# Smooth pass set-up: splitting the gathered own rows into XS and T on the Activation engine, and the order of the head-column copy

A Trainium2 kernel in raw Bass, reviewed for correctness before it was run.

## The reference

~~~python
import numpy as np
import jax
import jax.numpy as jnp
def _softmax(x, axis=-1):
    return jax.nn.softmax(x, axis=axis)
def _gelu(x):
    return jax.nn.gelu(x, approximate=True)
def _silu(x):
    return jax.nn.silu(x)
def _sigmoid(x):
    return jax.nn.sigmoid(x)
def _layernorm(x, axis=-1, eps=1e-05):
    m = jnp.mean(x, axis=axis, keepdims=True)
    v = jnp.var(x, axis=axis, keepdims=True)
    return (x - m) / jnp.sqrt(v + eps)
def _scatter_add(tgt, idx, src, axis=0):
    return tgt.at[idx].add(src)
def _segment_sum(src, seg, n):
    return jax.ops.segment_sum(src, seg, n)
kernel_name = 'mk_gnn_resnorm_d4_gnn_r64_7ea764'
def setup_inputs(seed: int=0):
    np.random.seed(seed)
    _w = jnp.asarray
    def _rec_inputs():
        import jax
        import jax.numpy as jnp
        _gk = jax.random.key(seed)
        x = -0.0001006 + 1 * jax.random.normal(jax.random.fold_in(_gk, 1), (50000, 96), jnp.float32)
        src = jax.random.randint(jax.random.fold_in(_gk, 2), (25000,), 0, 50000, jnp.int32)
        dst = jax.random.randint(jax.random.fold_in(_gk, 3), (25000,), 0, 50000, jnp.int32)
        _o = jnp.argsort(dst, stable=True)
        src = src[_o]
        dst = dst[_o]
        edge_attr_17 = jax.random.uniform(jax.random.fold_in(_gk, 11), (25000, 17), jnp.float32, 0.0, 1)
        return (x, src, dst, edge_attr_17)
    x, src, dst, edge_attr_17 = _rec_inputs()
    def _L0_gnn_setup():
        import jax, jax.numpy as jnp
        import numpy as np
        N = 50000
        E = 12500
        D = 96
        ED = 17
        key = jax.random.key(seed)
        ks = jax.random.split(key, 12)
        x = jax.random.normal(ks[0], (N, D), dtype=jnp.float32)
        edge_index = jax.random.randint(ks[1], (2, E), 0, N, dtype=jnp.int64)
        edge_attr = jax.random.uniform(ks[2], (E, ED), dtype=jnp.float32)
        s = 1.0 / np.sqrt(ED)
        W1 = jax.random.uniform(ks[3], (D, ED), jnp.float32, -s, s)
        b1 = jax.random.uniform(ks[4], (D,), jnp.float32, -s, s)
        s = 1.0 / np.sqrt(D)
        W2 = jax.random.uniform(ks[5], (D, D), jnp.float32, -s, s)
        b2 = jax.random.uniform(ks[6], (D,), jnp.float32, -s, s)
        Ws = jax.random.uniform(ks[7], (D, D), jnp.float32, -s, s)
        bs = jax.random.uniform(ks[8], (D,), jnp.float32, -s, s)
        Wn = jax.random.uniform(ks[9], (D, D), jnp.float32, -s, s)
        bn = jax.random.uniform(ks[10], (D,), jnp.float32, -s, s)
        return {'x': x, 'edge_index': edge_index, 'edge_attr': edge_attr, 'W1': W1, 'b1': b1, 'W2': W2, 'b2': b2, 'Ws': Ws, 'bs': bs, 'Wn': Wn, 'bn': bn}
    _L0_gnn_all = _L0_gnn_setup()
    _L0_gnn_in = {k: v for k, v in _L0_gnn_all.items() if k in ('W1', 'b1', 'W2', 'b2', 'Ws', 'bs', 'Wn', 'bn')}
    del _L0_gnn_all
    def _L1_gnn_setup():
        import jax, jax.numpy as jnp
        import numpy as np
        K = 10
        ALPHA = 0.1
        BETA = 0.9
        N_NODES = 50000
        N_EDGES = 12500
        D_FEAT = 96
        key = jax.random.key(seed)
        k1, k2, k3 = jax.random.split(key, 3)
        x = jax.random.normal(k1, (N_NODES, D_FEAT), dtype=jnp.float32)
        row = jax.random.randint(k2, (N_EDGES,), 0, N_NODES, dtype=jnp.int64)
        col = jax.random.randint(k3, (N_EDGES,), 0, N_NODES, dtype=jnp.int64)
        edge_index = jnp.stack([row, col], axis=0)
        return {'x': x, 'edge_index': edge_index}
    _L1_gnn_all = _L1_gnn_setup()
    _L1_gnn_in = {k: v for k, v in _L1_gnn_all.items() if k in ()}
    del _L1_gnn_all
    def _L2_gnn_setup():
        import jax, jax.numpy as jnp
        import numpy as np
        K = 16
        ALPHA = 0.1
        key = jax.random.key(seed)
        k1, k2 = jax.random.split(key)
        N, E, D = (50000, 12500, 96)
        x = jax.random.normal(k1, (N, D), dtype=jnp.float32)
        edge_index = jax.random.randint(k2, (2, E), 0, N, dtype=jnp.int64)
        return {'x': x, 'edge_index': edge_index}
    _L2_gnn_all = _L2_gnn_setup()
    _L2_gnn_in = {k: v for k, v in _L2_gnn_all.items() if k in ()}
    del _L2_gnn_all
    def _L3_gnn_setup():
        import jax, jax.numpy as jnp
        import numpy as np
        N_NODES = 50000
        def gcn_conv(x, src, dst, W, b):
            n = x.shape[0]
            ew = jnp.ones(src.shape[0], dtype=x.dtype)
            deg = jax.ops.segment_sum(ew, dst, num_segments=n)
            dinv = jnp.where(deg > 0, jax.lax.rsqrt(deg), 0.0).astype(x.dtype)
            norm = dinv[src] * dinv[dst]
            xw = x @ W
            msg = xw[src] * norm[:, None]
            out = jax.ops.segment_sum(msg, dst, num_segments=n)
            return out + b
        def prelu(x, a):
            return jnp.where(x > 0, x, a * x)
        key = jax.random.key(seed)
        k1, k2, k3, k4 = jax.random.split(key, 4)
        in_dim = z_dim = 96
        n_edges = 12500
        x = jax.random.normal(k1, (N_NODES, in_dim), dtype=jnp.float32)
        edge_index = jax.random.randint(k2, (2, n_edges), 0, N_NODES, dtype=jnp.int32)
        s1 = 1.0 / np.sqrt(in_dim)
        W1 = jax.random.uniform(k3, (in_dim, z_dim), jnp.float32, -s1, s1)
        W2 = jax.random.uniform(k4, (z_dim, z_dim), jnp.float32, -s1, s1)
        b1 = jnp.zeros((z_dim,), jnp.float32)
        b2 = jnp.zeros((z_dim,), jnp.float32)
        prelu_a = jnp.full((z_dim,), 0.25, jnp.float32)
        return {'x': x, 'edge_index': edge_index, 'W1': W1, 'b1': b1, 'W2': W2, 'b2': b2, 'prelu_a': prelu_a}
    _L3_gnn_all = _L3_gnn_setup()
    _L3_gnn_in = {k: v for k, v in _L3_gnn_all.items() if k in ('W1', 'b1', 'W2', 'b2', 'prelu_a')}
    del _L3_gnn_all
    return {'x': x, 'src': src, 'dst': dst, 'edge_attr_17': edge_attr_17, 'L0_gnn_W1': _L0_gnn_in['W1'], 'L0_gnn_b1': _L0_gnn_in['b1'], 'L0_gnn_W2': _L0_gnn_in['W2'], 'L0_gnn_b2': _L0_gnn_in['b2'], 'L0_gnn_Ws': _L0_gnn_in['Ws'], 'L0_gnn_bs': _L0_gnn_in['bs'], 'L0_gnn_Wn': _L0_gnn_in['Wn'], 'L0_gnn_bn': _L0_gnn_in['bn'], 'L3_gnn_W1': _L3_gnn_in['W1'], 'L3_gnn_b1': _L3_gnn_in['b1'], 'L3_gnn_W2': _L3_gnn_in['W2'], 'L3_gnn_b2': _L3_gnn_in['b2'], 'L3_gnn_prelu_a': _L3_gnn_in['prelu_a']}
def reference(x, src, dst, edge_attr_17, L0_gnn_W1, L0_gnn_b1, L0_gnn_W2, L0_gnn_b2, L0_gnn_Ws, L0_gnn_bs, L0_gnn_Wn, L0_gnn_bn, L3_gnn_W1, L3_gnn_b1, L3_gnn_W2, L3_gnn_b2, L3_gnn_prelu_a):
    import jax
    import jax.numpy as jnp
    def _L0_gnn_ref(x, edge_index, edge_attr, W1, b1, W2, b2, Ws, bs, Wn, bn):
        import jax, jax.numpy as jnp
        import numpy as np
        N = 50000
        E = 12500
        D = 96
        ED = 17
        src, dst = (edge_index[0], edge_index[1])
        h = jax.nn.relu(edge_attr @ W1.T + b1)
        w = h @ W2.T + b2
        msg = w * x[src]
        agg = jax.ops.segment_sum(msg, dst, num_segments=x.shape[0])
        return jax.nn.relu(x @ Ws.T + bs + agg @ Wn.T + bn)
    def _L1_gnn_ref(x, edge_index):
        import jax, jax.numpy as jnp
        import numpy as np
        K = 10
        ALPHA = 0.1
        BETA = 0.9
        N_NODES = 50000
        N_EDGES = 12500
        D_FEAT = 96
        n = x.shape[0]
        row, col = (edge_index[0], edge_index[1])
        ones = jnp.ones((edge_index.shape[1],), dtype=x.dtype)
        deg_row = jnp.maximum(jax.ops.segment_sum(ones, row, num_segments=n), 1.0)
        deg_col = jnp.maximum(jax.ops.segment_sum(ones, col, num_segments=n), 1.0)
        w = jax.lax.rsqrt(deg_row[row] * deg_col[col])
        def spmm(feat):
            msg = feat[col] * w[:, None]
            return jax.ops.segment_sum(msg, row, num_segments=n)
        h = x
        out = h
        for _ in range(K):
            out = spmm(out) * BETA + h * ALPHA
        theta = BETA ** K + ALPHA * sum((BETA ** i for i in range(K)))
        return out / jnp.asarray(theta, dtype=x.dtype)
    def _L2_gnn_ref(x, edge_index):
        import jax, jax.numpy as jnp
        import numpy as np
        K = 16
        ALPHA = 0.1
        N = x.shape[0]
        loop = jnp.arange(N, dtype=edge_index.dtype)
        row = jnp.concatenate([edge_index[0], loop])
        col = jnp.concatenate([edge_index[1], loop])
        deg = jax.ops.segment_sum(jnp.ones_like(col, dtype=x.dtype), col, num_segments=N)
        deg_inv_sqrt = jnp.where(deg > 0, jax.lax.rsqrt(jnp.maximum(deg, 1e-30)), 0.0)
        norm = (deg_inv_sqrt[row] * deg_inv_sqrt[col])[:, None]
        h = x
        for _ in range(K):
            h_neighbors = jax.ops.segment_sum(norm * h[row], col, num_segments=N)
            h = (1.0 - ALPHA) * h_neighbors + ALPHA * x
        return h
    def _L3_gnn_ref(x, edge_index, W1, b1, W2, b2, prelu_a):
        import jax, jax.numpy as jnp
        import numpy as np
        N_NODES = 50000
        def gcn_conv(x, src, dst, W, b):
            n = x.shape[0]
            ew = jnp.ones(src.shape[0], dtype=x.dtype)
            deg = jax.ops.segment_sum(ew, dst, num_segments=n)
            dinv = jnp.where(deg > 0, jax.lax.rsqrt(deg), 0.0).astype(x.dtype)
            norm = dinv[src] * dinv[dst]
            xw = x @ W
            msg = xw[src] * norm[:, None]
            out = jax.ops.segment_sum(msg, dst, num_segments=n)
            return out + b
        def prelu(x, a):
            return jnp.where(x > 0, x, a * x)
        n = x.shape[0]
        loop = jnp.arange(n, dtype=edge_index.dtype)
        src = jnp.concatenate([edge_index[0], loop])
        dst = jnp.concatenate([edge_index[1], loop])
        h = prelu(gcn_conv(x, src, dst, W1, b1), prelu_a)
        h = prelu(gcn_conv(h, src, dst, W2, b2), prelu_a)
        return h
    edge_index = jnp.stack([src, dst])
    x = _layernorm(x + _L0_gnn_ref(x, edge_index, edge_attr_17, L0_gnn_W1, L0_gnn_b1, L0_gnn_W2, L0_gnn_b2, L0_gnn_Ws, L0_gnn_bs, L0_gnn_Wn, L0_gnn_bn), axis=-1)
    x = _layernorm(x + _L1_gnn_ref(x, edge_index), axis=-1)
    x = _layernorm(x + _L2_gnn_ref(x, edge_index), axis=-1)
    x = _layernorm(x + _L3_gnn_ref(x, edge_index, L3_gnn_W1, L3_gnn_b1, L3_gnn_W2, L3_gnn_b2, L3_gnn_prelu_a), axis=-1)
    return x
_drawn_inputs = setup_inputs
def setup_inputs(seed=0):
    import zlib
    import numpy as np
    out = dict(_drawn_inputs(seed))
    spreads = {'L3_gnn_b1': (0.0, 0.1), 'L3_gnn_b2': (0.0, 0.1), 'L3_gnn_prelu_a': (0.25, 0.6)}
    factors = {'edge_attr_17': 4.752, 'L0_gnn_b1': 5.387, 'L0_gnn_b2': 4.652}
    for name, (base, spread) in spreads.items():
        noise = np.random.default_rng([zlib.crc32(name.encode()), seed]).standard_normal(out[name].shape)
        drawn = base * np.exp(spread * noise) if base else spread * noise
        out[name] = jnp.asarray(drawn.astype(out[name].dtype))
    for name, factor in factors.items():
        out[name] = (out[name] * factor).astype(out[name].dtype)
    return out
~~~

## The kernel before

This version failed with a data race:

~~~text
RaceCondition: Single-core race (core 0)
READ(XS) without proper synchronization with prior op WRITE(XS) which is Activation instruction #7656, but this READ is only synchronized with Activation instructions through #7655.
Prior Instruction I-63020 : ACT Activation wait:S[slot_filled0]>=1696 out=[dt.float32@XS_set:[[18912, 128], [1, 96]]] in=[dt.float32@T_set:[[18912, 128], [1, 96]], 0, dt.float32@root_d_set:[[196, 128], [1, 1]], 0] func=ActivationFunctionType.Copy 
Current Instruction I-63607 : ACT Activation out=[dt.float32@XS_set+18816:[[18912, 128], [1, 96]]] in=[dt.float32@XS_set:[[18912, 128], [1, 96]], 0, 1, 0] func=ActivationFunctionType.Copy  update:S[own_split]++1
~~~

Parts that the change does not touch are left out, as marked.

~~~python
from contextlib import ExitStack
import concourse.bass as bass
import numpy as np
from concourse import mybir
fp32 = mybir.dt.float32
bf16 = mybir.dt.bfloat16
i32 = mybir.dt.int32
ALU = mybir.AluOpType
ACT = mybir.ActivationFunctionType
AXX = mybir.AxisListType.X
N, E, D, ED = 50000, 25000, 96, 17
P = 128
NT = -(-E // P)
PL = E // NT
REST = E - PL * NT
U = 4
NI = NT // U
CH = NT // 2
PAD = 65000.0
BIG = 1 << 20
TROWS = P * NT
TR = TROWS + P
LO = 256
HP = 98
NODES = HP * 2 * LO
MAGIC = 12582912.0
MF = 8
F_IN, F_OUT, F_SSTART, F_PD, F_L1 = range(5)
R_KEY, R_COL, R_CE, R_L1, R_CR, R_IC, R_OWN = range(7)
UG = 4
NGP = NT // UG
RG = 7
RO = 4
RA = 4
NT1 = NT + 1
LAG = 2
SLOTS = 44
OWN = 22
LOT, LOTS, LOT_AT = 22, 9, 7
EPS = 1e-5
GD = UG * D
NP_ = 125
NJ = N // NP_
ZROWS = LO
ZJ = 25
K1, K2 = 10, 16
BETA = 0.9
THETA = BETA ** K1 + 0.1 * sum(BETA ** i for i in range(K1))
KAP = 1.0 + 0.1 / THETA
ROOTS = {
# ... lines 51 to 68 left out
class Tail:
    def __init__(self, prog, s, name, period, count, rows, h1_rows, out_rows, parts, tiles):
# ... lines 71 to 73 left out
        def tmp(n, shape):
            return s.enter_context(nc.sbuf_tensor(f"tail_{name}_{n}", shape, fp32))
# ... lines 76 to 158 left out
    def transpose(self, pe, n):
        R = self.parts
# ... lines 161 to 215 left out
    def join(self, pe, n):
        R = self.parts
# ... lines 218 to 261 left out
    def normal(self, act, n):
        R = self.parts
# ... lines 264 to 271 left out
class Program:
# ... lines 273 to 281 left out
    def sem(self, name):
        return self.ctx.enter_context(self.nc.semaphore(name))
    def local(self, name):
        handle = self.nc.alloc_semaphore(name=name)
        self.locals.append(handle)
        return handle
    def retire(self):
        for handle in self.locals:
            self.nc.release_semaphore(handle)
# ... lines 291 to 301 left out
    def dram(self, name, shape, dt=fp32):
        return self.nc.dram_tensor(name, shape, dt).ap()
    def build(self):
        nc, ctx = self.nc, self.ctx
        def sb(name, shape, dt=fp32):
            return ctx.enter_context(nc.sbuf_tensor(name, shape, dt))
        self.bank = [ctx.enter_context(nc.psum_tensor(f"bank{b}", [P, 512], fp32)) for b in range(8)]
# ... lines 309 to 344 left out
        with ExitStack() as s:
            def tmp(name, shape, dt=fp32):
                return s.enter_context(nc.sbuf_tensor(name, shape, dt))
            self.upper = tmp("upper", [P, P])
            with ExitStack() as s2:
                def tmp2(name, shape, dt=fp32):
                    return s2.enter_context(nc.sbuf_tensor(name, shape, dt))
# ... lines 352 to 373 left out
            with ExitStack() as s3:
                self.G = s3.enter_context(nc.sbuf_tensor("G1", [P, RG * GD], fp32))
                self.O = s3.enter_context(nc.sbuf_tensor("O1", [P, RO * GD], fp32))
# ... lines 377 to 403 left out
    def load_edges(self):
        nc, i = self.nc, self.i
        with ExitStack() as s:
            def tmp(name, shape, dt=fp32):
                return s.enter_context(nc.sbuf_tensor(name, shape, dt))
# ... lines 409 to 516 left out
    def count_edges(self):
        nc = self.nc
        with ExitStack() as s:
            def tmp(name, shape, dt=fp32):
                return s.enter_context(nc.sbuf_tensor(name, shape, dt))
# ... lines 522 to 543 left out
            rows_in = [self.shared(f"count_rows{b}", True) for b in range(2)]
            onehot, ohts, product, snapped, rounded, split, looked, nears, fars = (
                self.shared(f"count_{n}") for n in ("onehot", "ohts", "product", "snapped", "rounded", "split",
                                                    "looked", "nears", "fars"))
            block = s.enter_context(nc.Block())
# ... lines 549 to 556 left out
            def _(pool):
# ... lines 558 to 569 left out
                def body(n, b):
                    for u in range(U):
# ... lines 572 to 574 left out
                        nc.gpsimd.tensor_sub(fine[u % 2][:, :], snap[u % 2][:, :], coarse[u % 2][:, :]
                                             ).then_inc(split.sem, 1)
                steps(pool, body)
            @block.sync
# ... lines 579 to 653 left out
            def _(pe):
# ... lines 655 to 666 left out
                def lookup(t, u, b):
                    pe.wait_ge(split.sem, split.at + t + 1)
                    if not (isinstance(t, int) and t < 2):
                        pe.wait_ge(fars.sem, fars.at + t - 1)
# ... lines 671 to 692 left out
            def _(act):
                act.wait_ge(zeroed, 2)
                def body(n, b):
                    for u in range(U):
                        act.wait_ge(product.sem, product.at + n * U + u)
                        if not (isinstance(n, int) and n * U + u < 2):
                            act.wait_ge(split.sem, split.at + n * U + (u - 1))
                        nc.scalar.activation(snap[u % 2][:, :], hist[0], ACT.Copy).then_inc(snapped.sem, 1)
                        act.wait_ge(snapped.sem, snapped.at + n * U + (u + 1))
# ... lines 702 to 707 left out
    def node_records(self):
        nc = self.nc
        with ExitStack() as s:
            def tmp(name, shape, dt=fp32):
                return s.enter_context(nc.sbuf_tensor(name, shape, dt))
            M = 2 * LO
# ... lines 714 to 781 left out
    def prepare(self):
        nc, i = self.nc, self.i
        T, XS = self.T, self.XS
        with ExitStack() as s:
            def tmp(name, shape, dt=fp32):
                return s.enter_context(nc.sbuf_tensor(name, shape, dt))
# ... lines 788 to 796 left out
            XR, XA = 4, 2
            X = [tmp(f"prep_x{k}", [NP_, GD]) for k in range(XR)]
            A = [tmp(f"prep_a{k}", [NP_, GD]) for k in range(XA)]
# ... lines 800 to 805 left out
            S = {n: self.local(f"prep_{n}") for n in (
# ... lines 807 to 814 left out
            JN = NJ // U
# ... lines 816 to 1223 left out
    def load_records(self):
        nc = self.nc
        with ExitStack() as s:
            def tmp(name, shape, dt=fp32):
                return s.enter_context(nc.sbuf_tensor(name, shape, dt))
# ... lines 1229 to 1284 left out
    def passes(self, name, mode):
        nc, i = self.nc, self.i
        K = {"power": K1, "smooth": K2}.get(mode, 1)
# ... lines 1288 to 1302 left out
         turned, copied, product, active) = (sig[n] for n in names)
        stored = [self.shared(f"pass_stored{r}", True) for r in range(RO)]
        hstored = self.shared("pass_hstored", True)
        ended = self.shared("pass_ended", True)
        sent = self.shared("pass_sent", pool_dma=True)
        filled = self.filled
        G, O, T, XS, hval, headw, tail = self.G, self.O, self.T, self.XS, self.hval, self.headw, self.tail
        hsum, carry_in = (self.bank[0][:, k * D:(k + 1) * D] for k in range(2))
        uses = NGP // RG
        stores = -(-NGP // RO)
        updates = (K - 1) * NGP
        def group(x, g, of=None):
            r = g if of is None else g % of
            return x[:, r * GD:(r + 1) * GD]
        def cols(x, g):
            return group(x, g) if g < NGP else x[:, NT * D:NT1 * D]
        def size(g):
            return UG if g < NGP else 1
        def slot_of(t):
            return t % (RG * UG)
        def cell(x, t, of):
            return x[:, t % of * D:(t % of + 1) * D]
        def bank_of(p, g):
            return self.bank[1 + (p * NGP + g) % RA]
        def sum_of(p, t):
            return bank_of(p, t // UG)[:, t % UG * D:(t % UG + 1) * D]
        def groups_before(r, n):
            return len(range(r, n, RO))
        with ExitStack() as s:
            def tmp(n, shape, dt=fp32):
                return s.enter_context(nc.sbuf_tensor(f"{name}_{n}", shape, dt))
            if smooth:
                hown, hx = tmp("hown", [P, D])[:, :], tmp("hx", [P, D])[:, :]
                split = self.sem("own_split")
            if power:
                own_landed, own_copied = self.sem("own_landed"), self.sem("own_copied")
            if conv:
                Z, zt, H = ([tmp(f"{n}{k}", sh) for k in range(2)] for n, sh in (("z", [P, GD]), ("zt", [D + 1, U * P]),
                                                                               ("h", [P, GD])))
                zones, weight = self.sem(f"{name}_ones"), self.v1 if mode == "conv1" else self.v2
            if not conv or out_rows:
                stat, mv = tmp("stat", [P, UG * 6]), tmp("mv", [P, UG * 2])
                mean = [tmp(f"mean{k}", [P, UG]) for k in range(2)]
                s1, o1, s2, o2 = ([tmp(f"{n}{k}", [P, UG]) for k in range(2)] for n in ("s1", "o1", "s2", "o2"))
            tails = None
            if power:
                tails = Tail(self, s, "d", 4, NJ // U, self.x3d, None, self.out, NP_, NJ)
            if smooth:
                tails = Tail(self, s, "c", 5, NGP + 1, self.x3t[TR:2 * TR, :], self.h1t[TR:2 * TR, :], self.outc, P, NT)
                lots = [tmp(f"lot{k}", [P, LOT * D]) for k in range(1)]
                lot_in, lot_out = self.sem("lot_in"), self.sem("lot_out")
            block = s.enter_context(nc.Block())
            def background(kind, eng, p, g):
                if tails and 1 <= g <= SLOTS:
                    tails.turn(kind, eng, p * SLOTS + g - 1)
            def gathered(p, t):
                return filled[slot_of(t)].at + 16 * ((p + smooth) * uses + t // (RG * UG) + 1)
            def own_there(t):
                return filled[slot_of(t)].at + 16 * (t // (RG * UG) + 1)
            def landed(p, g):
                return scanned.at + p * NT + min((g + 1) * UG + 1, NT)
            def send(pool, g):
                pool.wait_ge(normed.sem, normed.at + g + 1)
                for t in range(g * UG, min((g + 1) * UG, NT1)):
                    nc.gpsimd.indirect_dma_start(
                        out=self.out, out_offset=bass.IndirectOffsetOnAxis(ap=self.tgt_d[:, t:t + 1], axis=0),
                        in_=T[:, t * D:(t + 1) * D], in_offset=None, bounds_check=N - 1, oob_is_err=False,
                    ).then_inc(sent.sem, 16)
            @block.gpsimd
            def _(pool):
                self.start(pool)
                if smooth:
                    for t in range(NT):
                        nc.gpsimd.indirect_dma_start(
                            out=T[:, t * D:(t + 1) * D], out_offset=None, in_=first,
                            in_offset=bass.IndirectOffsetOnAxis(ap=self.own2[:, t:t + 1], axis=0),
                        ).then_inc(filled[slot_of(t)].sem, 16)
                        if t >= (RG - 1) * UG:
                            pool.wait_ge(filled[slot_of(t - (RG - 1) * UG)].sem, own_there(t - (RG - 1) * UG))
                for p in range(K):
                    index = later[(p + 1) % 2] if p else index0
                    if p:
                        if power:
                            for t in range((p - 1) * OWN, min(p * OWN, NT)):
                                nc.gpsimd.indirect_dma_start(
                                    out=XS[:, t * D:(t + 1) * D], out_offset=None, in_=self.x1t,
                                    in_offset=bass.IndirectOffsetOnAxis(ap=self.own1[:, t:t + 1], axis=0),
                                ).then_inc(own_landed, 16)
                        if smooth and p - LOT_AT in range(LOTS):
                            k = p - LOT_AT
                            pool.wait_ge(lot_in, 16 * (k + 1 + (k == LOTS - 1)))
                            for t in range(k * LOT, min((k + 1) * LOT, NT1)):
                                nc.gpsimd.indirect_dma_start(
                                    out=self.out, out_offset=bass.IndirectOffsetOnAxis(ap=self.tgt_s[:, t:t + 1], axis=0),
                                    in_=lots[0][:, (t - k * LOT) * D:(t - k * LOT + 1) * D], in_offset=None,
                                    bounds_check=N - 1, oob_is_err=False).then_inc(lot_out, 16)
                        for r in range(RO):
                            pool.wait_ge(stored[r].sem, stored[r].at + 16 * p * groups_before(r, NGP))
                        pool.wait_ge(hstored.sem, hstored.at + 16 * p)
                    for g in range(NGP):
                        if p or g >= RG:
                            pool.wait_ge(used.sem, used.at + p * NT + (g - RG + 1) * UG)
                        for t in range(g * UG, (g + 1) * UG):
                            if smooth and p == 0 and g < RG:
                                pool.wait_ge(filled[slot_of(t)].sem, own_there(NT - RG * UG + t))
                            nc.gpsimd.indirect_dma_start(
                                out=cell(G, t, RG * UG), out_offset=None,
                                in_=tables[0:table_at + (2 - p % 2) * TR, :] if p else first,
                                in_offset=bass.IndirectOffsetOnAxis(ap=index[:, t:t + 1], axis=0),
                            ).then_inc(filled[slot_of(t)].sem, 16)
                        if out_rows and g >= LAG:
                            send(pool, g - LAG)
                if out_rows:
                    for g in range(NGP - LAG, NGP + 1):
                        send(pool, g)
                    pool.wait_ge(sent.sem, sent.at + 16 * NT1)
                if smooth:
                    pool.wait_ge(lot_out, 16 * NT1)
            @block.scalar
            def _(act):
                a = nc.scalar
                def prepare(t):
                    act.wait_ge(filled[slot_of(t)].sem, gathered(0, t))
                    slot = cell(G, t, RG * UG)
                    a.activation(slot, slot, ACT.Copy, scale=before[:, t:t + 1]).then_inc(scaled.sem, 1)
                def pass_on(p, g):
                    q = p * NGP + g
                    act.wait_ge(stored[g % RO].sem, stored[g % RO].at
                                + 16 * (p * groups_before(g % RO, NGP) + groups_before(g % RO, g)))
                    if smooth:
                        act.wait_ge(summed.sem, summed.at + q + 1)
                    else:
                        act.wait_ge(scanned.sem, landed(p, g))
                    for t in range(g * UG, (g + 1) * UG):
                        last = a.activation(cell(O, t, RO * UG), sum_of(p, t), ACT.Copy, scale=coef[:, t:t + 1])
                    last.then_inc(made.sem, 1)
                    by = self.kcoef if power else coef
                    for t in range(g * UG, (g + 1) * UG):
                        last = a.activation(sum_of(p, t), sum_of(p, t), ACT.Copy, scale=by[:, t:t + 1])
                    last.then_inc(kept.sem, 1)
                def weigh(g):
                    p = K - 1
                    if power:
                        act.wait_ge(scanned.sem, landed(p, g))
                        for t in range(g * UG, (g + 1) * UG):
                            last = a.activation(sum_of(p, t), sum_of(p, t), ACT.Copy, scale=self.lcoef[:, t:t + 1])
                        last.then_inc(kept.sem, 1)
                        return
                    act.wait_ge(summed.sem, summed.at + p * NGP + g + 1)
                    if conv and g >= 2:
                        act.wait_ge(turned.sem, turned.at + g - 1)
                    by = self.dinv_d if conv else self.both
                    if g == NGP:
                        a.activation(Z[g % 2][:, 0:D], hval[:, :], ACT.Copy, scale=by[:, 0:1]).then_inc(kept.sem, 1)
                        return
                    for t in range(g * UG, (g + 1) * UG):
                        to = Z[g % 2][:, t % UG * D:(t % UG + 1) * D] if conv else T[:, t * D:(t + 1) * D]
                        last = a.activation(to, sum_of(p, t), ACT.Copy, scale=by[:, t:t + 1])
                    last.then_inc(kept.sem, 1)
                def lift(g):
                    act.wait_ge(turned.sem, turned.at + g + 1)
                    if g >= 2:
                        act.wait_ge(product.sem, product.at + g - 1)
                    m = size(g) * P
                    a.activation(zt[g % 2][0:D, 0:m], self.bank[5][0:D, 0:m], ACT.Copy).then_inc(copied.sem, 1)
                def pass_h1(g):
                    act.wait_ge(active.sem, active.at + g + 1)
                    x, h = cols(XS, g), H[g % 2]
                    for u in range(size(g)):
                        c, t = slice(u * D, (u + 1) * D), g * UG + u if g < NGP else 0
                        last = a.activation(x[:, c], h[:, c], ACT.Copy, scale=self.dinv_d[:, t:t + 1])
                    last.then_inc(normed.sem, 1)
                def root(g):
                    act.wait_ge(stats.sem, stats.at + g + 1)
                    if g >= 2:
                        act.wait_ge(normed.sem, normed.at + g - 1)
                    m, k = size(g), g % 2
                    var = mv[:, 0:2 * m].rearrange("p (u c) -> p u c", c=2)[:, :, 1]
                    last = a.activation(s1[k][:, 0:m], var, ACT.Sqrt, bias=self.eps["x1"][:, :], scale=1.0)
                    if power:
                        last = a.activation(s2[k][:, 0:m], var, ACT.Sqrt, bias=self.eps["twice"][:, :],
                                            scale=ROOTS["twice"][0])
                    last.then_inc(rooted.sem, 1)
                def normal(g):
                    act.wait_ge(inverted.sem, inverted.at + g + 1)
                    x, y = cols(T, g), cols(XS, g)
                    for u in range(size(g)):
                        c = slice(u * D, (u + 1) * D)
                        if not out_rows:
                            a.activation(y[:, c], x[:, c], ACT.Identity, bias=o2[g % 2][:, u:u + 1],
                                         scale=s2[g % 2][:, u:u + 1])
                        last = a.activation(x[:, c], x[:, c], ACT.Identity, bias=o1[g % 2][:, u:u + 1],
                                            scale=s1[g % 2][:, u:u + 1])
                    last.then_inc(normed.sem, 1)
                if smooth:
                    for t in range(NT):
                        act.wait_ge(filled[slot_of(t)].sem, own_there(t))
                        a.activation(cell(XS, t, NT), cell(T, t, NT), ACT.Copy, scale=self.root_d[:, t:t + 1])
                        a.activation(cell(T, t, NT), cell(T, t, NT), ACT.Copy, scale=self.both[:, t:t + 1]
                                     ).then_inc(split, 1)
                    a.activation(XS[:, NT * D:NT1 * D], XS[:, 0:D], ACT.Copy).then_inc(split, 1)
                for p in range(K):
                    if looped and p < K - 1:
                        for g in range(NGP + 2 * (p == 0)):
                            if p == 0:
                                if g < NGP:
                                    for t in range(g * UG, (g + 1) * UG):
                                        prepare(t)
                                if g >= 2:
                                    pass_on(0, g - 2)
                            else:
                                pass_on(p, g)
                            background("act", act, p, g)
                        continue
                    if power:
                        act.wait_ge(own_landed, 16 * NT)
                        a.activation(XS[:, NT * D:NT1 * D], XS[:, 0:D], ACT.Copy).then_inc(own_copied, 1)
                    for g in range(NGP + 4):
                        if looped:
                            if g < NGP:
                                weigh(g)
                            if 0 <= g - 1 <= NGP:
                                root(g - 1)
                            if 0 <= g - 2 <= NGP:
                                normal(g - 2)
                            if g < NGP:
                                background("act", act, p, g)
                        else:
                            if g <= NGP:
                                weigh(g)
                            if 0 <= g - 1 <= NGP:
                                lift(g - 1)
                            if out_rows and 0 <= g - 2 <= NGP:
                                root(g - 2)
                            if 0 <= g - 3 <= NGP:
                                if out_rows:
                                    normal(g - 3)
                                else:
                                    pass_h1(g - 3)
            @block.tensor
            def _(pe):
                def turn(g):
                    pe.wait_ge(kept.sem, kept.at + g + 1)
                    if g:
                        pe.wait_ge(copied.sem, copied.at + g)
                    for u in range(size(g)):
                        last = nc.tensor.transpose(self.bank[5][0:D, u * P:(u + 1) * P], Z[g % 2][:, u * D:(u + 1) * D],
                                                   self.ident[:, :])
                    last.then_inc(turned.sem, 1)
                def mult(g):
                    pe.wait_ge(copied.sem, copied.at + g + 1)
                    if g >= 2:
                        pe.wait_ge(active.sem, active.at + g - 1)
                    for u in range(size(g)):
                        last = nc.tensor.matmul(self.bank[6 + g % 2][:, u * D:(u + 1) * D], zt[g % 2][:, u * P:(u + 1) * P],
                                                weight[:, :], start=True, stop=True)
                    last.then_inc(product.sem, 1)
                def carry_over(p):
                    pe.wait_ge(tailed.sem, tailed.at + p + 1)
                    pe.wait_ge(used.sem, used.at + (p + 1) * NT)
                    nc.tensor.matmul(carry_in, carry[:, :], tail[:, :], start=True, stop=True).then_inc(carried.sem, 1)
                if conv:
                    pe.wait_ge(zones, 2)
                for p in range(K):
                    if looped:
                        for g in range(NGP):
                            background("pe", pe, p, g)
                        carry_over(p)
                        continue
                    for g in range(NGP + 2):
                        if g == NGP:
                            carry_over(p)
                        if g <= NGP:
                            turn(g)
                        if g:
                            mult(g - 1)
            @block.vector
            def _(dve):
                v = nc.vector
                steps = [0]
                def link(ins):
                    steps[0] += 1
                    ins.then_inc(inner.sem, 1)
                    dve.wait_ge(inner.sem, inner.at + steps[0])
                if coef is None:
                    link(v.tensor_copy(headw[:, :], head[:, :]))
                else:
                    link(v.tensor_scalar(headw[:, :], head[:, :], coef[:, 0:1], None, ALU.mult))
                if conv:
                    for x in zt:
                        v.memset(x[D:D + 1, :], 1.0).then_inc(zones, 1)
                if smooth:
                    dve.wait_ge(split, NT + 1)
                    link(v.tensor_scalar(hown, T[:, 0:D], coef[:, 0:1], None, ALU.mult))
                    link(v.tensor_scalar(hx, XS[:, 0:D], coef[:, 0:1], None, ALU.mult))
                    link(v.tensor_single_scalar(self.both[:, :], self.dinv_d[:, :], 0.9, op=ALU.mult))
                def sum_up(p, g):
                    last, b = p == K - 1, bank_of(p, g)[:, 0:GD]
                    if power:
                        dve.wait_ge(kept.sem, kept.at + p * NGP + g + 1)
                        dve.wait_ge(ready.sem, ready.at + (p - 1) * NGP + g + 1)
                        if g == 0:
                            dve.wait_ge(own_copied, 1)
                        link(v.tensor_tensor(out=b, in0=b, in1=group(T, g), op=ALU.add))
                        link(v.scalar_tensor_tensor(out=group(T, g), in0=group(XS, g), scalar=KAP, in1=b, op0=ALU.mult,
                                                    op1=ALU.add))
                        dve.sem_inc(summed.sem, 1)
                        return
                    dve.wait_ge(scanned.sem, landed(p, g))
                    if conv:
                        v.tensor_tensor(out=b, in0=b, in1=group(XS, g), op=ALU.add).then_inc(summed.sem, 1)
                        return
                    if p:
                        dve.wait_ge(ready.sem, ready.at + (p - 1) * NGP + g + 1)
                    if last:
                        link(v.scalar_tensor_tensor(out=b, in0=group(XS, g), scalar=10.0, in1=b, op0=ALU.mult,
                                                    op1=ALU.add))
                    v.tensor_tensor(out=b, in0=b, in1=group(T, g), op=ALU.add).then_inc(summed.sem, 1)
                def update(p, g):
                    there, b = group(T, g), bank_of(p, g)[:, 0:GD]
                    dve.wait_ge(kept.sem, kept.at + p * NGP + g + 1)
                    if smooth:
                        v.tensor_tensor(out=there, in0=b, in1=group(XS, g), op=ALU.add).then_inc(ready.sem, 1)
                    elif p == 0:
                        v.tensor_copy(there, b).then_inc(ready.sem, 1)
                    else:
                        dve.wait_ge(ready.sem, ready.at + (p - 1) * NGP + g + 1)
                        v.tensor_tensor(out=there, in0=there, in1=b, op=ALU.add).then_inc(ready.sem, 1)
                def spread(g):
                    if smooth and g < NGP:
                        dve.wait_ge(kept.sem, kept.at + updates + g + 1)
                    if g:
                        dve.wait_ge(rooted.sem, rooted.at + g)
                    m, x = size(g), cols(T, g)
                    for u in range(m):
                        last = v.bn_stats(out=stat[:, u * 6:(u + 1) * 6], in_=x[:, u * D:(u + 1) * D])
                    link(last)
                    for u in range(m):
                        last = v.bn_aggr(out=mv[:, u * 2:(u + 1) * 2], in_=stat[:, u * 6:(u + 1) * 6])
                    link(last)
                    link(v.tensor_single_scalar(mean[g % 2][:, 0:m],
                                                mv[:, 0:2 * m].rearrange("p (u c) -> p u c", c=2)[:, :, 0], -1.0,
                                                op=ALU.mult))
                    dve.sem_inc(stats.sem, 1)
                def invert(g):
                    dve.wait_ge(rooted.sem, rooted.at + g + 1)
                    if g >= 2:
                        dve.wait_ge(normed.sem, normed.at + g - 1)
                    m, k = size(g), g % 2
                    sc, of, sd, od, mu = (x_[k][:, 0:m] for x_ in (s1, o1, s2, o2, mean))
                    link(v.reciprocal(sc, sc))
                    last = v.tensor_tensor(out=of, in0=mu, in1=sc, op=ALU.mult)
                    if power:
                        link(v.reciprocal(sd, sd))
                        last = v.tensor_tensor(out=od, in0=mu, in1=sd, op=ALU.mult)
                    if smooth:
                        t = g * UG if g < NGP else 0
                        link(v.tensor_tensor(out=sd, in0=sc, in1=self.dinv_d[:, t:t + m], op=ALU.mult))
                        last = v.tensor_tensor(out=od, in0=mu, in1=sd, op=ALU.mult)
                    last.then_inc(inverted.sem, 1)
                def activate(g):
                    dve.wait_ge(product.sem, product.at + g + 1)
                    if g >= 2 and not out_rows:
                        dve.wait_ge(normed.sem, normed.at + g - 1)
                    m, h = size(g), H[g % 2]
                    z = self.bank[6 + g % 2][:, 0:m * D]
                    link(v.scalar_tensor_tensor(
                        out=h[:, 0:m * D].rearrange("p (u d) -> p u d", d=D), in0=z.rearrange("p (u d) -> p u d", d=D),
                        scalar=0.0, in1=self.slope[:, :].unsqueeze(1).to_broadcast([P, m, D]), op0=ALU.min,
                        op1=ALU.mult))
                    link(v.scalar_tensor_tensor(out=h[:, 0:m * D], in0=z, scalar=0.0, in1=h[:, 0:m * D], op0=ALU.max,
                                                op1=ALU.add))
                    dve.sem_inc(active.sem, 1)
                    if out_rows:
                        x = cols(T, g)
                        link(v.tensor_tensor(out=x, in0=x, in1=h[:, 0:m * D], op=ALU.add))
                        spread(g)
                def finish_heads(p):
                    last = p == K - 1
                    dve.wait_ge(carried.sem, carried.at + p + 1)
                    dve.wait_ge(used.sem, used.at + (p + 1) * NT)
                    ht = T[:, NT * D:NT1 * D]
                    if conv:
                        link(v.tensor_tensor(out=hval[:, :], in0=hval[:, :], in1=carry_in, op=ALU.add))
                        link(v.tensor_tensor(out=hval[:, :], in0=hval[:, :], in1=XS[:, NT * D:NT1 * D], op=ALU.add))
                        dve.sem_inc(summed.sem, 1)
                        return
                    done = v.scalar_tensor_tensor(out=hval[:, :], in0=carry_in, scalar=coef[:, 0:1], in1=hval[:, :],
                                                  op0=ALU.mult, op1=ALU.add)
                    if not last:
                        done.then_inc(hmade.sem, 1)
                        dve.wait_ge(hmade.sem, hmade.at + p + 1)
                        if smooth:
                            link(v.scalar_tensor_tensor(out=hown, in0=hval[:, :], scalar=coef[:, 0:1], in1=hx,
                                                        op0=ALU.mult, op1=ALU.add))
                            if p == K - 2:
                                link(v.scalar_tensor_tensor(out=hown, in0=hx, scalar=10.0, in1=hown,
                                                            op0=ALU.mult, op1=ALU.add))
                        elif p == 0:
                            link(v.tensor_copy(ht, hval[:, :]))
                        else:
# ... lines 1704 to 1861 left out
_INS = ['x', 'src', 'dst', 'edge_attr_17', 'L0_gnn_W1', 'L0_gnn_b1', 'L0_gnn_W2', 'L0_gnn_b2', 'L0_gnn_Ws', 'L0_gnn_bs',
        'L0_gnn_Wn', 'L0_gnn_bn', 'L3_gnn_W1', 'L3_gnn_b1', 'L3_gnn_W2', 'L3_gnn_b2', 'L3_gnn_prelu_a']
_OUTS = [((N, D), 'float32')]
def kernel(**inputs):
# ... lines 1866 to 1871 left out
    for name in _INS:
        a = _np.ascontiguousarray(inputs[name])
        arrays[f"in_{name}_dram"] = a
        args.append(nc.dram_tensor(f"in_{name}_dram", a.shape, _mybir.dt.from_np(a.dtype), kind="ExternalInput").ap())
    for i, (shape, dtype) in enumerate(_OUTS):
        dt = _mybir.dt.from_np(_np.dtype(dtype))
        args.append(nc.dram_tensor(f"out_{i}_dram", shape, dt, kind="ExternalOutput").ap())
# ... lines 1879 to 1882 left out
~~~

## The change

The smooth pass gathers every edge's own destination row into `T`. The Activation engine then turns each row into two scaled copies: `XS`, the constant term, and `T`, the starting state. Column block `NT` of `XS` is afterwards filled from block 0 for the head rows. The change makes the Activation engine wait for its own `split` increments before that last copy, so that the copy reads finished data.

~~~diff
--- before.py
+++ after.py
@@ -1499,8 +1499,9 @@
                         act.wait_ge(filled[slot_of(t)].sem, own_there(t))
                         a.activation(cell(XS, t, NT), cell(T, t, NT), ACT.Copy, scale=self.root_d[:, t:t + 1])
                         a.activation(cell(T, t, NT), cell(T, t, NT), ACT.Copy, scale=self.both[:, t:t + 1]
                                      ).then_inc(split, 1)
+                    act.wait_ge(split, NT)
                     a.activation(XS[:, NT * D:NT1 * D], XS[:, 0:D], ACT.Copy).then_inc(split, 1)
                 for p in range(K):
                     if looped and p < K - 1:
                         for g in range(NGP + 2 * (p == 0)):
~~~

## The check

The check is the build for the chip, then a run in the instruction-level simulator with its race detector on. The run must end, and the outputs must be finite and agree with the reference within bounds. The ways it can end:

A. it passes
B. a data race: two accesses to the same memory (SBUF, PSUM or DRAM) that nothing orders, a PSUM bank conflict among them
C. a semaphore race: a wait that different increments can meet, or an increment or clear that is not ordered with a wait and can change what the wait sees
D. deadlock or hang: instructions wait on each other for ever, whether the build finds the cycle, the simulator stops, or the run times out
E. NaN or inf turns up in an output or on the way
F. wrong values: finite, but they differ from the reference by more than the check allows
G. a read of memory that was never written or still holds another tile's data, or an access out of bounds
H. the build refuses the kernel: no space, an operand or instruction that the hardware rules do not allow, or a check of the builder such as low-precision accumulation
I. the chip stops the program with an error

## The review, before the run

**The reported race.** The write of `XS[:, 0:D]` at t = 0 carries no increment. The next Activation instruction, the in-place scaling of `T` cell 0, carries `.then_inc(split, 1)`. The detector counts Activation instructions in order ("through #7655"), so an increment by a later activation covers every earlier activation.

E = 25000 gives NT = 196. `act.wait_ge(split, NT)` therefore waits for all 196 loop increments, which covers the 392 split activations, the t = 0 `XS` write among them. `count_edges` already uses the same self-wait, on `snapped`, between two Activation instructions.

**Counts on `split`.** The loop gives 196 increments and the head copy gives one, for 197 in total. The new wait asks for 196, all from earlier instructions of the same queue, so it cannot block on itself. `dve.wait_ge(split, NT + 1)` asks for 197 and is still reachable. Only the Activation engine increments `split`, and it is a `self.sem` made for this pass, so no other increment can meet either wait.

**Readers of XS and T after the split.**
- VectorE computes `hown` and `hx` after `split` reaches 197, so both block-0 writes are covered.
- `sum_up` and `update` come later in the same VectorE queue and inherit that order.
- `normal` rewrites `XS` only after `inverted`, which follows from VectorE work that has seen `split`.
- In `weigh`, the writes of `T` follow `summed`, after VectorE has read the group.

**`self.both`.** It is the split's scale and is then overwritten by `tensor_single_scalar(self.both, self.dinv_d, 0.9)`. The overwrite follows the 197 wait, so every split read is done. The last-pass reads in `weigh` come after `summed`.

**Own gathers.** There are 28 slots and 196/28 = 7 uses each. At t >= 24 Pool waits for gather t-24, so t = 0 has landed before t = 28 reuses its semaphore. The last 28 gathers are closed by `own_there(NT - RG * UG + t)` = 16·7 before the first gathers into `G`. `gathered(0, t)` starts at 16·8, which matches the `(p + smooth) * uses` offset.

**Deadlock.** Pool's own gathers wait only on DMA completions. The split waits on those gathers, and VectorE waits on the split. `prepare` and `pass_on` come after the split in the Activation queue. The new wait adds no edge back to VectorE or Pool.

**Numerics.** Take u' = 0.9·dinv²·(S u + u) + 0.1·dinv·x. The update `T = coef*sum + XS` works if `XS` = x/(9·dinv) and the initial `T` is u plus that term. In the last pass, `0.9·dinv·(S + T + 10·XS)` gives h + x, the residual sum. Head arithmetic agrees: `hown = coef*hval + hx`, with ten more `hx` at `p == K - 2`. The initial contents of `root_d`, `both` and `coef` are elided, so this is a consistency check only.

**Final smooth trip.** `kept` reaches 15·49 before `weigh`, matching `updates`. `s1` and `mv` are reused only after `normed` and `rooted`.

**Lots.** Nine lots of 22 cover 197 columns, used at p = 7 to 15. The last waits for 16·10, which fits two loads into that lot. The tail needs about 250 of 704 turns and so should finish during p = 5. The sync-side loads and their `lot_out` waits are not shown.

**Space and build.** No buffer or shape changes, and the previous version already built and reached the simulator.

**Least trusted place.** The earlier run stopped at the start of the smooth pass. The report is therefore silent on the remaining smooth trips, the lot loads, the head finish and the two convolution passes. In particular, the `filled[...].at` advance after smooth must include the extra seven uses per slot, and that line is elided. The visible parts of those passes are ordered.

Chances: A 68%, B 12%, C 2%, D 5%, E 2%, F 8%, G 2%, H 0.5%, I 0.5%.

Forecast: A.

## The result

The version deadlocked.

~~~text
DeadlockException: Deadlock detected!
simulate(): machine quiescent with 5 timeline(s) still parked — deadlock:
  core 0 I-103171: parked on SemWait { wait: SyncWait { sync_type: semaphore, id: 235, ant_name: Some("pass_normed"), wait_mode: sem_ge_imm, wait_value: Some(152), wait_reg: None }, receive_overhead_ns: 8 }
  core 0 I-104420: parked on SemWait { wait: SyncWait { sync_type: semaphore, id: 225, ant_name: Some("pass_summed"), wait_mode: sem_ge_imm, wait_value: Some(887), wait_reg: None }, receive_overhead_ns: 4 }
  core 0 I-105265: parked on SemWait { wait: SyncWait { sync_type: semaphore, id: 227, ant_name: Some("pass_kept"), wait_mode: sem_ge_imm, wait_value: Some(1328), wait_reg: None }, receive_overhead_ns: 12 }
  core 0 I-105932: parked on SemWait { wait: SyncWait { sync_type: semaphore, id: 117, ant_name: Some("slot_filled12"), wait_mode: sem_ge_imm, wait_value: Some(3712), wait_reg: None }, receive_overhead_ns: 11 }
  core 0 I-108334: parked on SemWait { wait: SyncWait { sync_type: semaphore, id: 97, ant_name: Some("barrier_Pool_Activation_PE_DVE_SP_release"), wait_mode: sem_ge_imm, wait_value: Some(1), wait_reg: None }, receive_overhead_ns: 0 }
  Core 0: PL waits for ACT, ACT waits for DVE, DVE waits for PL.
  The program has branches, so an instruction said to be still to come may never run.
  Core 0: PL is stuck at I-103171 (RegisterMove, just before kernel.py:1367): pass_normed (Sem235) is 151 and must be >= 152. ACT I-104444 (Activation, kernel.py:1494) would add 1, but comes 18 instructions after I-104420, where ACT is stuck; 49 more instructions would add to it.
  Core 0: ACT is stuck at I-104420 (EventSemaphore, just before kernel.py:1460): pass_summed (Sem225) is 886 and must be >= 887. DVE I-105942 (TensorTensor, kernel.py:1614) would add 1, but comes 6 instructions after I-105932, where DVE is stuck; 47 more instructions would add to it.
  Core 0: DVE is stuck at I-105932 (EventSemaphore, just before kernel.py:1742): slot_filled12 (Sem117) is 3696 and must be >= 3712. PL I-103184 (DMACopy, kernel.py:1408) would add 16, but comes 9 instructions after I-103171, where PL is stuck; 6 more instructions would add to it.
  Core 0: SP is stuck at I-108334 (EventSemaphore): barrier_Pool_Activation_PE_DVE_SP_release (Sem97) is 0 and must be >= 1. PL I-108337 (EventSemaphore) would add 4, but comes 765 instructions after I-103171, where PL is stuck.
  ... the rest is left out
~~~

## The repair

A later version passed the same check. Against the failing version:

~~~diff
--- before.py
+++ after.py
@@ -27,19 +27,19 @@
 MF = 8
 F_IN, F_OUT, F_SSTART, F_PD, F_L1 = range(5)
 R_KEY, R_COL, R_CE, R_L1, R_CR, R_IC, R_OWN = range(7)
 UG = 4
 NGP = NT // UG
 RG = 7
 RO = 4
 RA = 4
 NT1 = NT + 1
-LAG = 2
+LAG = 6
 SLOTS = 44
 OWN = 22
 LOT, LOTS, LOT_AT = 22, 9, 7
 EPS = 1e-5
 GD = UG * D
 NP_ = 125
 NJ = N // NP_
 ZROWS = LO
 ZJ = 25
~~~

## Why

The fault is the distance between Pool's gathers and its scatters in the pass that writes `self.out` through `send`. The lines that form it are `LAG = 2`, `if out_rows and g >= LAG: send(pool, g - LAG)`, Activation's `normal(g - 3)`, and `landed`, which asks for `min((g + 1) * UG + 1, NT)` scanned tiles.

**Which trip.** Slot 12 serves t = 12, 40, 68, 96, 124, 152 and 180, seven uses in a pass. The tool names one pending add and "6 more", so none has been made and DVE waits for t = 12. For `pass_normed`, the named add plus 49 more is 50. That is every group 0 to 49, so Pool waits in `send(0)`. For `pass_summed`, 48 of 50 adds remain, so Activation waits in `weigh(2)`.

The distances agree.
- If each indirect DMA is a register move and a DMA, the four scatters of `send(0)` put the gather of t = 12 nine instructions on.
- If only a call's surplus wait costs an instruction, the last activation of `normal(0)` is 18 after the wait of `weigh(2)`.

**Code order, then the cycle.**
- Pool, trip g = 2: it gathers t = 8 to 11, then calls `send(0)`. The gather of t = 12 belongs to trip 3, after `send(0)`.
- Activation: `weigh(2)` belongs to trip 2. `normal(0)` is first reached in trip 3, after `weigh(3)`.
- DVE: the wait on slot 12 comes first. The add to `pass_summed` comes 6 instructions later, because `sum_up(0, 2)` needs 3·4 + 1 = 13 scanned tiles, the thirteenth being t = 12.

So Pool waits for `normal(0)`, held behind `weigh(2)`. `weigh(2)` waits for the third sum, held behind the scan of t = 12. That scan waits for a gather held behind `send(0)`. PE's wait on `pass_kept` fits an unfinished `weigh(2)`, and SP waits at a barrier behind Pool.

**The change under review.** The wait on `split` has no part in this. The earlier run stopped in the smooth pass. This one passed that point and stopped in the non-looped pass with `out_rows`, so the cycle was already there, hidden by the race.

**The repair.** Its one changed line is `LAG = 6`. For G up to 44, `normal(G)` follows `weigh(G + 3)`, which needs tile 4·(G + 4), the first of group G + 4. Pool must have issued that group before `send(G)`, so by the visible lines a lag of 4 is the least. A lag of 3 would stop at `weigh(3)`, which needs t = 16 (not run). With 6, `send(0)` comes after t = 24 to 27. The trailing loop `range(NGP - LAG, NGP + 1)` becomes 43 to 49, so all 50 groups are still sent. The repair removes the cycle rather than hiding it, and the later version passed.

**Not settled.** DVE's main loop is left out, so whether 4 or 5 suffices is open (not run). The reported targets for `pass_normed`, `pass_summed` and `pass_kept` are each one above a plain sum of the visible increments, taking one `sum_up` per group in the power pass. The source of that extra one is not visible, and the trips above rest on the counts of remaining adds.

## On a chip

It would hang on a chip too: by the code and the tool's report, each of the three engines waits, in its own queue, ahead of the work that another of them is waiting for, whatever the timing. The Trainium skill, in "Debugging Trainium Hangs", gives an unsatisfiable set of semaphore waits as one cause of kernel hangs; no chip run is shown.

## The review in hindsight

The review handled the changed line well: its counts on `split` held, and the run got past the smooth pass. It also noted that the earlier report was silent on the two convolution passes.

The step that went wrong is "The visible parts of those passes are ordered." No trace stands behind that sentence. The Deadlock paragraph stays within the smooth pass, and D was given 5%.

Three lines, with `weigh`'s wait on `summed` and `sum_up`'s wait on `landed`, all printed, would have shown the cycle. `send(pool, g - LAG)` with `LAG = 2` puts the wait for `normal(0)` in Pool's trip 2, before t = 12 is gathered. The Activation loop first reaches `normal(g - 3)` in trip 3, after `weigh(2)` and `weigh(3)`. `landed(0, 2)` is 13 tiles, one more than Pool has issued by then. Comparing the lags, 2 on Pool against 3 plus one tile of look-ahead, is enough without the elided DVE loop, granted that a tile is scanned after it is gathered.

The review's least trusted place, the passes that the earlier run never reached, did hold the fault. The detail it singled out there, the advance of `filled[...].at` after smooth, was sound for slot 12: it stood at 3696, one add below DVE's target of 3712, with exactly seven adds of 16 pending.

## What to carry to other kernels

When one engine queue both feeds a pipeline and drains it, add up the stages and any look-ahead between the feed and the drained result, in groups. The drain must trail the feed by at least that many groups, or its wait stands in front of the feed it depends on. When a change clears an early failure, trace the later passes as if they were new, because the earlier run never reached them.
